# A change to a kernel

A Trainium2 kernel in raw Bass. Each change is traced through the code before it is run; then its result is given, and at the end why.

## The inputs

The reference program's inputs, by name, type and shape:

~~~text
x: float32 [1, 1024, 128]
cond_1024: float32 [1, 128]
ctx_1024: float32 [1, 6404, 128]
L0_xcond_q_mu: float32 [1, 1, 128]
L0_xcond_q_logsig: float32 [1, 1, 128]
L0_xcond_lnkv_g: float32 [128]
L0_xcond_lnkv_b: float32 [128]
L0_xcond_lnq_g: float32 [128]
L0_xcond_lnq_b: float32 [128]
L0_xcond_lnm_g: float32 [128]
L0_xcond_lnm_b: float32 [128]
L0_xcond_lnp_g: float32 [128]
L0_xcond_lnp_b: float32 [128]
L0_xcond_wk: float32 [128, 128]
L0_xcond_bk: float32 [128]
L0_xcond_wv: float32 [128, 128]
L0_xcond_bv: float32 [128]
L0_xcond_wq: float32 [128, 128]
L0_xcond_bq: float32 [128]
L0_xcond_wu: float32 [128, 128]
L0_xcond_bu: float32 [128]
L0_xcond_w1: float32 [128, 128]
L0_xcond_b1: float32 [128]
L0_xcond_w2: float32 [128, 128]
L0_xcond_b2: float32 [128]
L0_ffn_ln1_w: float32 [128]
L0_ffn_ln1_b: float32 [128]
L0_ffn_q_w: float32 [128, 128]
L0_ffn_q_b: float32 [128]
L0_ffn_k_w: float32 [128, 128]
L0_ffn_k_b: float32 [128]
L0_ffn_v_w: float32 [128, 128]
L0_ffn_v_b: float32 [128]
L0_ffn_o_w: float32 [128, 128]
L0_ffn_o_b: float32 [128]
L0_ffn_ln2_w: float32 [128]
L0_ffn_ln2_b: float32 [128]
L0_ffn_router_w: float32 [128, 16]
L0_ffn_fc1_w: float32 [16, 128, 512]
L0_ffn_fc1_b: float32 [16, 512]
L0_ffn_fc2_w: float32 [16, 512, 128]
L0_ffn_fc2_b: float32 [16, 128]
L1_xcond_ln1_w: float32 [128]
L1_xcond_ln1_b: float32 [128]
L1_xcond_ln2_w: float32 [128]
L1_xcond_ln2_b: float32 [128]
L1_xcond_Wq: float32 [1024, 128]
L1_xcond_Wkv: float32 [2048, 128]
L1_xcond_Wo: float32 [128, 1024]
L1_ffn_rW1: float32 [128, 256]
L1_ffn_rb1: float32 [256]
L1_ffn_rW2: float32 [256, 4]
L1_ffn_rb2: float32 [4]
L1_ffn_We1: float32 [4, 128, 512]
L1_ffn_be1: float32 [4, 512]
L1_ffn_We2: float32 [4, 512, 128]
L1_ffn_be2: float32 [4, 128]
~~~

## The kernel

This version passes the check below. Parts that the changes do not touch are left out, as marked.

~~~python
import concourse.bass as bass
from concourse import mybir
from contextlib import ExitStack
F32 = mybir.dt.float32
F32R = mybir.dt.float32r
BF16 = mybir.dt.bfloat16
U32 = mybir.dt.uint32
ALU = mybir.AluOpType
ACT = mybir.ActivationFunctionType
AX = mybir.AxisListType.X
ds = bass.ds
P = 128
D = 128
TOKENS = 1024
TT = TOKENS // P
CTX = 6404
CT = CTX // P
# ... lines 18 to 26 left out
GROUP = 4
# ... lines 28 to 35 left out
KEYS = CTX + TOKENS
STEP = 2 * P
NS = KEYS // STEP
LAST = KEYS - NS * STEP
STEPS = NS + 1
# ... lines 41 to 43 left out
assert CAP == P and REST0 == NS * STEP and LAST == REST and LAST % 2 == 0
# ... lines 45 to 61 left out
    def at(self, n):
        return self.total + n
# ... lines 64 to 67 left out
class Core:
    def __init__(self, nc, ctx):
        self.nc, self.ctx, self.signals, self.names = nc, ctx, {}, 0
        self.ps = ctx.enter_context(nc.psum_tensor("banks", [P, 8, 512], F32))
# ... lines 72 to 79 left out
        at = sum(COL_N[:COLS.index(name)]) + n
# ... lines 81 to 135 left out
def transpose_rows(k, src, dst, gain=None, shift=None):
    turned, kept = k.sig("turned"), k.sig("turned_kept")
    with k.nc.Block() as block:
# ... lines 139 to 151 left out
        def _(act):
# ... lines 153 to 155 left out
            else:
                act.activation(dst[:, 512:1024], k.ps[:, 1, :], ACT.Identity, bias=shift,
                               scale=gain).then_inc(kept.sem, 1)
# ... lines 159 to 189 left out
def split_columns(k, v, bank, bias, scale, whole, high, low):
    keep(k, v, v.tensor_scalar(whole, bank, bias, scale, ALU.add, ALU.mult))
    keep(k, v, v.tensor_copy(high, whole))
    keep(k, v, v.tensor_tensor(low, whole, high.bitcast(F32), ALU.subtract))
def load_context(k, A, rows, rest):
# ... lines 195 to 197 left out
    with k.nc.Block() as block:
# ... lines 199 to 232 left out
        def _(act):
            for n, (piece, parts, a, tiles) in enumerate(pieces):
                act.wait_ge(shifted.sem, shifted.at(n + 1))
                for t in range(tiles):
                    last = act.activation(piece[:, t, :], piece[:, t, :], ACT.Identity,
                                          bias=k.shift[0:parts, a + t:a + t + 1],
                                          scale=k.stat[0:parts, 2, a + t:a + t + 1])
# ... lines 240 to 243 left out
def slot_keys_values(k, rows, rest, k_high, k_low, values):
# ... lines 245 to 250 left out
    with ExitStack() as ctx:
# ... lines 252 to 258 left out
        with nc.Block() as block:
# ... lines 260 to 278 left out
            def early(i):
                return isinstance(i, int) and i < 2
            def first(i):
                return isinstance(i, int) and i == 0
            def turn(pe, i, r, tiles, parts):
                pe.wait_ge(staged_s.sem, staged_s.at(1) + number(i))
                if not first(i):
# ... lines 286 to 291 left out
            def project(pe, i, r, tiles, parts):
                pe.wait_ge(input_s.sem, input_s.at(1) + number(i))
                if not first(i):
# ... lines 295 to 299 left out
                if not first(i):
# ... lines 301 to 348 left out
def value_sum(k, values, vsum):
    summed = k.sig("values_summed")
    with ExitStack() as ctx:
# ... lines 352 to 357 left out
        with k.nc.Block() as block:
            @block.tensor
            def _(pe):
                pe.matmul(k.ps[:, 0, 0:1], part[:], k.ones[:, 0:1], start=True, stop=True).then_inc(summed.sem, 1)
            @block.vector
            def _(v):
                v.wait_ge(summed.sem, summed.at(1))
                keep(k, v, v.tensor_scalar(vsum[:], k.ps[:, 0, 0:1], EPS_ATTN, None, ALU.mult))
        summed.total += 1
def slot_scores_and_updates(k, k_high, k_low, values, q_high, q_low, total, meanwhile):
# ... lines 368 to 371 left out
    RING = 3
    with ExitStack() as ctx:
        key = k.sb("key_tile", [P, RING, 2, P], F32R, ctx=ctx)
        probs = k.sb("slot_probs", [P, RING, TOKENS], ctx=ctx)
        value = k.sb("value_tile", [P, RING, D], ctx=ctx)
        small = k.sb("slot_small", [P, RING, 4], ctx=ctx)
        scores = [k.ps[:, bank:bank + 2, :] for bank in (0, 2, 6)]
        update = k.ps[:, 4:6, :]
        def early(i):
            return isinstance(i, int) and i < RING
# ... lines 382 to 391 left out
        with nc.Block() as block:
            @block.gpsimd
            def _(pool):
# ... lines 395 to 399 left out
                def step(i, r, parts):
# ... lines 401 to 406 left out
                    if not isinstance(i, int) or i + RING <= CT:
                        stage(i + RING, r, REST if isinstance(i, int) and i + RING == CT else P)
# ... lines 409 to 419 left out
            def _(pe):
                def score(i, r):
# ... lines 422 to 424 left out
                    for c in range(2):
                        cols = slice(c * 512, (c + 1) * 512)
                        pe.matmul(scores[r][:, c, :], key[:, r, 0, :], q_high[:, cols], start=True, stop=False)
                        pe.matmul(scores[r][:, c, :], key[:, r, 1, :], q_high[:, cols], start=False, stop=False)
                        last = pe.matmul(scores[r][:, c, :], key[:, r, 0, :], q_low[:, cols], start=False, stop=True)
                    last.then_inc(scores_s.sem, 1)
                def add(i, r, parts):
                    first, final = isinstance(i, int) and i == 0, isinstance(i, int) and i == CT
                    pe.wait_ge(scaled_s.sem, scaled_s.at(1) + i)
                    pe.wait_ge(probs_s.sem, probs_s.at(1) + i)
                    for c in range(2):
                        last = pe.matmul(update[:, c, :], value[0:parts, r, :], probs[0:parts, r, c * 512:(c + 1) * 512],
                                         start=first, stop=final)
                    last.then_inc(update_s.sem, 1)
                def step(i, r, parts):
                    score(i, r)
                    if not isinstance(i, int) or i >= 2:
# ... lines 442 to 446 left out
            def _(v):
                def bound(i, r, parts):
                    v.wait_ge(scores_s.sem, scores_s.at(1) + i)
                    v.reduce_max(small[0:parts, r, 0:1], scores[r][0:parts].rearrange("p b c -> p (b c)"),
# ... lines 451 to 459 left out
                def count(i, r, parts):
                    v.wait_ge(recip_s.sem, recip_s.at(1) + i)
                    v.wait_ge(total_s.sem, total_s.at(1) + i)
                    v.scalar_tensor_tensor(out=total[0:parts], in0=probs[0:parts, r, :], scalar=small[0:parts, r, 3:4],
                                           in1=total[0:parts], op0=ALU.mult, op1=ALU.add).then_inc(total_s.sem, 1)
                def step(i, r, parts):
                    if isinstance(i, int) and i == 0:
                        bound(i, r, parts)
                        return
                    before = tile_before(i, r)
                    invert(*before, P)
                    bound(i, r, parts)
                    count(*before, P)
# ... lines 473 to 478 left out
            def _(act):
                def step(i, r, parts):
# ... lines 481 to 484 left out
                    act.activation(probs[0:parts, r, :], scores[r][0:parts].rearrange("p b c -> p (b c)"), ACT.Exp,
                                   bias=small[0:parts, r, 1:2], scale=SLOT_SCALE,
# ... lines 487 to 492 left out
def slot_normalise(k, total, vsum, update, inverse):
    summed, updated = k.sig("total_summed"), k.sig("update_taken")
    with k.nc.Block() as block:
        @block.tensor
        def _(pe):
            for t in range(TT):
                last = pe.matmul(k.ps[:, 0, t:t + 1], total[:, t * P:(t + 1) * P], k.ones[:, 0:1], start=True, stop=True)
            last.then_inc(summed.sem, 1)
# ... lines 501 to 506 left out
        def _(v):
            v.wait_ge(summed.sem, summed.at(1))
            keep(k, v, v.tensor_scalar(inverse[:], k.ps[:, 0, 0:TT], CTX * EPS_ATTN, None, ALU.add))
            keep(k, v, v.reciprocal(inverse[:], inverse[:]))
    summed.total += 1
# ... lines 512 to 531 left out
def slot_attention(k, A, whole=True):
    with ExitStack() as ctx:
# ... lines 534 to 555 left out
        with k.nc.Block() as block:
            @block.scalar
            def _(act):
                act.activation(sigma[:], k.row("L0_xcond_q_logsig"), ACT.Exp).then_inc(exp_s.sem, 1)
# ... lines 560 to 598 left out
def causal_attention(k, xaT, values, context, sent):
    nc = k.nc
    parts = nc.dram_tensor("query_key_parts", [4, P, TOKENS], F32, kind="Internal").ap()
    S = {name: k.sig("causal_" + name) for name in (
        "parted", "loaded_even", "loaded_odd", "cleared", "fill", "peak", "peaked", "negated", "turned", "shift", "score", "expd",
        "added", "kept", "back", "inverted", "context", "grouped")}
    LOADED, LOADS = ("loaded_even", "loaded_odd"), 6 * 16
    def inc(name, instruction):
        instruction.then_inc(S[name].sem, 1)
    def wait(engine, name, n):
        if n > 0:
            engine.wait_ge(S[name].sem, S[name].at(n))
    zeroed, keys_cleared = k.sig("experts_zeroed"), k.sig("causal_keys_cleared")
    with ExitStack() as ctx:
# ... lines 613 to 615 left out
        with ExitStack() as inner:
            whole = k.sb("split_whole", [P, TOKENS], ctx=inner)
            split = k.sb("split_parts", [P, 4, TOKENS], F32R, ctx=inner)
            for n, (w, b, scale) in enumerate((("L0_ffn_q_w", "L0_ffn_q_b", float(HD0) ** -0.5),
                                               ("L0_ffn_k_w", "L0_ffn_k_b", 1.0))):
                def take(v, half, bank):
                    cols = slice(half * 512, (half + 1) * 512)
                    split_columns(k, v, bank, k.col(b), scale, whole[:, cols], split[:, 2 * n, cols],
# ... lines 624 to 645 left out
        probs = k.sb("causal_probs", [P, 2, GROUP, TOKENS], ctx=ctx)
# ... lines 647 to 682 left out
        def load(sp, g):
            r = g % 2
            wait(sp, "score", NP * (g - 1))
# ... lines 686 to 711 left out
        def score(pe, g, n):
# ... lines 713 to 716 left out
            wait(pe, "expd", NP * g + n - 1)
# ... lines 718 to 721 left out
            inc("score", last)
        def add(pe, g, j):
            wait(pe, "expd", NP * g + until[j + 1])
# ... lines 725 to 727 left out
            for a, b in pieces(j * P, TOKENS):
                for h in range(GROUP):
                    last = pe.matmul(out[32 * h:32 * h + 32, a // 512, a % 512:(b - 1) % 512 + 1],
                                     value[:, j, g % 2, 32 * h:32 * h + 32], probs[:, j % 2, h, a - j * P:b - j * P],
                                     start=j == 0, stop=j == (3 if a < 512 else TT - 1))
            inc("added", last)
        def tensor_group(pe, g):
            after = None if g == NG - 1 else 0 if g is None else g + 1
            behind = 0 if g is None else BEHIND
            for n in range(NP + behind):
                if g is not None and n < NP:
                    score(pe, g, n)
# ... lines 740 to 766 left out
        def scalar_group(act, g):
            after = None if g == NG - 1 else 0 if g is None else g + 1
            behind = 0 if g is None else BEHIND
            for n in range(NP + behind):
                if g is not None and n < NP:
                    j, h, a, b = for_probs[n]
                    wait(act, "score", NP * g + n + 1)
                    if h == 0 and a == 0:
                        wait(act, "added", TT * g + max(j - 1, 0))
                    inc("expd", act.activation(probs[:, j % 2, h, a:b], spread[:, 2 + n % 2, 0:b - a], ACT.Exp))
# ... lines 777 to 834 left out
def route(k, xt, xtT, router, weights, scatter, gather):
    nc = k.nc
    with ExitStack() as ctx:
# ... lines 838 to 842 left out
        probs = sb("router_probs", [P, TT, E0])
        total = sb("router_total", [P, TT, 1])
        chosen = sb("chosen", [P, TT, 2 * E0])
        before = sb("chosen_before", [P, TT + 1, 2 * E0])
# ... lines 847 to 855 left out
        with nc.Block() as block:
# ... lines 857 to 873 left out
            def _(v):
# ... lines 875 to 880 left out
                keep(k, v, v.tensor_tensor(probs[:], logits[:], best[:, :, 0:1].to_broadcast([P, TT, E0]),
# ... lines 882 to 884 left out
        with nc.Block() as block:
            @block.scalar
            def _(act):
                act.activation(probs[:], probs[:], ACT.Exp).then_inc(exp_s.sem, 1)
            @block.vector
            def _(v):
# ... lines 891 to 894 left out
                keep(k, v, v.memset(before[:, 0, :], 0.0))
                for t in range(TT):
                    keep(k, v, v.tensor_tensor(before[:, t + 1, :], before[:, t, :], chosen[:, t, :], ALU.add))
                keep(k, v, v.tensor_tensor(before[:, 0:TT, E0:2 * E0], before[:, 0:TT, E0:2 * E0],
                                           before[:, TT:TT + 1, 0:E0].to_broadcast([P, TT, E0]), ALU.add))
                v.wait_ge(exp_s.sem, exp_s.at(1))
                keep(k, v, v.reduce_sum(total[:].squeeze(2), probs[:], axis=AX))
                keep(k, v, v.reciprocal(total[:], total[:]))
                keep(k, v, v.tensor_tensor(probs[:], probs[:], total[:].to_broadcast([P, TT, E0]), ALU.mult))
        exp_s.total += 1
        with nc.Block() as block:
            @block.tensor
            def _(pe):
                pe.matmul(k.ps[:, 1, 0:TT * 2 * E0], upper[:], chosen[:].rearrange("p t e -> p (t e)"), start=True,
                          stop=False)
                pe.matmul(k.ps[:, 1, 0:TT * 2 * E0], k.ones[:], before[:, 0:TT, :].rearrange("p t e -> p (t e)"),
                          start=False, stop=True).then_inc(ready.sem, 1)
            @block.vector
            def _(v):
# ... lines 914 to 924 left out
                for n in range(2):
                    keep(k, v, v.tensor_tensor(product[:, :, n * E0:(n + 1) * E0], probs[:],
# ... lines 927 to 942 left out
def sixteen_experts(k, A, xt, weights, scatter, gather, sent, back):
    nc = k.nc
    got = nc.dram_tensor("experts_out", [E0 * CAP, D], F32, kind="Internal").ap()
    RING = 4
    S = {name: k.sig("expert_" + name) for name in (
        "sent", "rows", "biases", "bias_scaled", "turned", "input", "up", "gelu", "down", "scaled", "stored", "back")}
    LOADED = [k.sig(f"expert_loaded_{r}") for r in range(RING)]
    with ExitStack() as ctx:
# ... lines 951 to 989 left out
        def early(e):
            return isinstance(e, int) and e < 2
# ... lines 992 to 1002 left out
        def tensor_step(pe, e, r, q):
            if isinstance(e, int):
# ... lines 1005 to 1013 left out
            if not (isinstance(e, int) and e == 0):
# ... lines 1015 to 1127 left out
def dense_experts(k, A):
    nc = k.nc
    S = {name: k.sig("dense_" + name) for name in (
        "loaded", "router_up", "router_gelu", "router_down", "up", "gelu", "down", "added", "counted")}
    with ExitStack() as ctx:
# ... lines 1133 to 1146 left out
        probs = sb("dense_probs", [P, TT, E1])
# ... lines 1148 to 1153 left out
        with nc.Block() as block:
# ... lines 1155 to 1163 left out
            def _(pool):
                pool.iota(expert[:], [[1, E1]], base=0, channel_multiplier=0,
                          allow_small_or_imprecise_dtypes=True).then_inc(S["counted"].sem, 1)
        with nc.Block() as block:
# ... lines 1168 to 1186 left out
            def _(v):
# ... lines 1188 to 1196 left out
                keep(k, v, v.tensor_tensor(probs[:], logits[:, :, 0:E1], best[:, :, 0:1].to_broadcast([P, TT, E1]),
# ... lines 1198 to 1202 left out
        with nc.Block() as block:
            @block.scalar
            def _(act):
                act.activation(probs[:], probs[:], ACT.Exp).then_inc(S["counted"].sem, 1)
            @block.vector
            def _(v):
                v.wait_ge(S["counted"].sem, 2)
                keep(k, v, v.reduce_sum(total[:].squeeze(2), probs[:], axis=AX))
                keep(k, v, v.reciprocal(total[:], total[:]))
                keep(k, v, v.tensor_tensor(probs[:], probs[:], total[:].to_broadcast([P, TT, E1]), ALU.mult))
                keep(k, v, v.tensor_tensor(probs[:], probs[:], chosen[:, 0], ALU.mult))
        with nc.Block() as block:
            @block.tensor
            def _(pe):
                for t in range(TT):
                    pe.transpose(k.ps[0:E1, t // 4, t % 4 * P:(t % 4 + 1) * P], probs[:, t, :],
# ... lines 1219 to 1227 left out
        with nc.Block() as block:
# ... lines 1229 to 1266 left out
            def _(v):
                for e in range(E1):
                    for t in range(TT):
# ... lines 1270 to 1272 left out
                        v.scalar_tensor_tensor(out=k.x[:, t, :],
                                               in0=k.ps[:, 4 + 2 * (e % 2) + t // 4, t % 4 * P:(t % 4 + 1) * P],
                                               scalar=probs[:, t, e:e + 1], in1=k.x[:, t, :], op0=ALU.mult,
# ... lines 1276 to 1291 left out
def perceiver_attention(k, A, rows):
    nc = k.nc
    S = {name: k.sig(name) for name in (
        "weights", "staged", "vsource", "kproj", "khigh", "klow", "vproj", "vready", "vodd",
        "score", "expd", "pv", "counted", "fill", "peak", "qproj", "qhigh", "qlow", "klaid", "peaked", "shifted",
        "shift_row", "folded", "denominators", "inverted", "evacuated", "output", "summed")}
    rate = {"klaid": 1, "staged": 2, "kproj": 1, "khigh": 1, "klow": 1, "vready": 1, "score": 4, "expd": 4, "pv": 2,
            "counted": 2, "fill": 4, "peak": 4}
    of_rest = {"fill": 1, "peak": 1}
    per = {name: n * NS + of_rest.get(name, n) for name, n in rate.items()}
    with ExitStack() as ctx:
# ... lines 1303 to 1312 left out
        probs = k.sb("probs", [P, 4, 512], ctx=ctx)
# ... lines 1314 to 1322 left out
        scores = k.ps[:, 0:2, :]
# ... lines 1324 to 1330 left out
        with nc.Block() as block:
            @block.vector
            def _(v):
# ... lines 1334 to 1341 left out
                v.memset(value_odd[:, NS, :], 0.0).then_inc(cleared.sem, 1)
                v.memset(value_rest[:], 0.0).then_inc(cleared.sem, 1)
                v.wait_ge(cleared.sem, cleared.at(10))
                v.sem_inc(S["score"].sem, 4)
        cleared.total += 10
        S["score"].total += 4
        def at(name, h, j, n):
            return S[name].at(n) + h * per[name] + j * rate[name]
        def inc(name, instruction, n=1):
            instruction.then_inc(S[name].sem, n)
        def wait(engine, name, value):
            if not isinstance(value, int) or value > 0:
                engine.wait_ge(S[name].sem, value)
        def width(j):
            return (LAST if isinstance(j, int) and j == NS else STEP)
        def stage_keys(pool, h, hp, j, r):
            wait(pool, "score", at("score", h, j, -4))
            for rows_, tile in ((slice(0, P), key_a), (slice(0, HD1), key_b)):
                inc("staged", pool.tensor_copy(tile[rows_, r, :], keys[hp][rows_, ds(j * STEP, STEP)]))
        def stage_odd_value(pool, h, j, r):
            wait(pool, "pv", at("pv", h, j, -2))
            inc("vready", pool.tensor_copy(value[:, r].rearrange("p a d -> p (a d)"),
                                           value_odd[:, ds(j, 1), :].squeeze(1)))
        def stage_source(act, pair, j, r):
            w = width(j)
            wait(act, "vproj", S["vproj"].at(-1) + pair * STEPS + j)
            inc("vsource", act.activation(source[:, r, 0:w], k.zT[:, ds(j * STEP, w)], ACT.Copy))
        def keep_values(act, pair, h, j, r):
            wait(act, "vproj", S["vproj"].at(1) + pair * STEPS + j)
            wait(act, "pv", at("pv", h, j, -2))
            if width(j) == LAST:
                inc("vready", act.activation(value_rest[0:LAST, :], vbank[0:LAST, 0:HD1], ACT.Copy))
                inc("vodd", act.activation(value_odd[0:LAST, NS, 0:HD1], vbank[0:LAST, HD1:P], ACT.Copy))
                return
            made = vbank[:, 0:2 * P].rearrange("p (a h d) -> p a h d", a=2, h=2)
            inc("vready", act.activation(value[:, r], made[:, :, 0, :], ACT.Copy))
            inc("vodd", act.activation(value_odd[:, ds(j, 1), :].rearrange("p o (a d) -> p (o a) d", a=2),
                                       made[:, :, 1, :], ACT.Copy))
        def make_values(pe, pair, j, r):
            rows_ = min(width(j), P)
            wait(pe, "vsource", S["vsource"].at(1) + pair * STEPS + j)
            wait(pe, "vodd", S["vodd"].at(0) + pair * STEPS + j)
            for a in range(width(j) // rows_ if rows_ == P else 1):
                last = pe.matmul(vbank[0:rows_, a * P:(a + 1) * P], source[:, r, a * rows_:(a + 1) * rows_], wv[:],
                                 start=True, stop=True)
            inc("vproj", last)
        def score_unit(pe, hp, r, keys_, bank, c):
            cols = slice(c * 512, (c + 1) * 512)
            rows_ = slice(0, keys_.stop - keys_.start)
            pe.matmul(scores[rows_, bank, :], key_a[:, r, keys_], q_a[hp][:, cols], start=True, stop=False)
            return pe.matmul(scores[rows_, bank, :], key_b[:, r, keys_], q_b[hp][:, cols], start=False, stop=True)
        def make_scores(pe, h, hp, j, r, c):
            if c == 0:
                wait(pe, "staged", at("staged", h, j, 2))
            for a in range(2):
                wait(pe, "expd", at("expd", h, j, 2 * c + a - 1))
                inc("score", score_unit(pe, hp, r, slice(a * P, (a + 1) * P), a, c))
        def make_rest_scores(pe, h, hp):
            wait(pe, "staged", at("staged", h, NS, 2))
            for c in range(2):
                wait(pe, "expd", at("expd", h, NS, c - 1))
                inc("score", score_unit(pe, hp, NS % 2, slice(0, LAST), c, c), 2)
        def add_products(pe, h, j, r, c, start, last_step):
            wait(pe, "vready", at("vready", h, j, 1))
            wait(pe, "expd", at("expd", h, j, 2 * c + 2))
            for a in range(2):
                last = pe.matmul(out[a * HD1:(a + 1) * HD1, c, :], value[:, r, a, :], probs[:, 2 * c + a, :],
                                 start=start, stop=last_step and a != c)
            inc("pv", last)
        def add_rest_products(pe, h, hp):
            wait(pe, "vready", at("vready", h, NS, 1))
            wait(pe, "expd", at("expd", h, NS, 4))
            values = value[:, NS % 2, 0, :] if hp else value_rest[:]
            for c in range(2):
                last = pe.matmul(out[c * HD1:(c + 1) * HD1, c, :], values, probs[:, 2 * c, :], start=False, stop=True)
            inc("pv", last, 2)
        def fill_peaks(pe, kp, g, gp, j, part):
            if part == 0 and gp == 0:
                wait(pe, "klaid", at("klaid", kp, j, 1))
            for b in range(2):
                wait(pe, "peak", at("peak", g, j, max(0, b - 1) if first_fill(j, part) else 2 * part + b - 1))
                for n in range(2):
                    t = 4 * part + 2 * b + n
                    last = pe.matmul(fills[:, b, n * STEP:(n + 1) * STEP], q_a[gp][:, t * P:(t + 1) * P],
                                     keys[gp][:, ds(j * STEP, STEP)], start=True, stop=True)
                inc("fill", last)
        def first_fill(j, part):
            return isinstance(j, int) and j == 0 and part == 0
        def fill_rest_peaks(pe, kp, g, gp):
            if gp == 0:
                wait(pe, "klaid", at("klaid", kp, NS, 1))
            wait(pe, "peak", at("peak", g, NS, -1))
            for t in range(TT):
                last = pe.matmul(fills[:, 0, t * LAST:(t + 1) * LAST], q_a[gp][:, t * P:(t + 1) * P],
                                 keys[gp][:, REST0:KEYS], start=True, stop=True)
            inc("fill", last)
        def make_keys(pe, kp, j):
            w = width(j)
            wait(pe, "khigh", at("khigh", kp, j, 0))
            wait(pe, "klow", at("klow", kp, j, 0))
            inc("kproj", pe.matmul(kbank[:, 0:w], wk[:], k.zT[:, ds(j * STEP, w)], start=True, stop=True))
        def keep_high_keys(act, kp, j):
            w = width(j)
            wait(act, "kproj", at("kproj", kp, j, 1))
            wait(act, "klow", at("klow", kp, j, 0))
            inc("khigh", act.activation(pair_keys[:, 0, 0:w], kbank[:, 0:w], ACT.Copy))
        def keep_low_keys(v, kp, j):
            w = width(j)
            wait(v, "khigh", at("khigh", kp, j, 1))
            wait(v, "klaid", at("klaid", kp, j, 0))
            inc("klow", v.tensor_tensor(pair_keys[:, 1, 0:w], kbank[:, 0:w], pair_keys[:, 0, 0:w].bitcast(F32),
                                        ALU.subtract))
        def lay_keys(act, kp, j):
            w = width(j)
            wait(act, "klow", at("klow", kp, j, 1))
            for n in range(2):
                for part in range(2):
                    last = act.activation(keys[n][halves[part], ds(j * STEP, w)],
                                          pair_keys[halves[n], part, 0:w].bitcast(F32), ACT.Copy)
            inc("klaid", last)
        def tensor_step(pe, pair, kp, h, hp, g, gp, j, r, first, before):
            if h is not None:
                make_scores(pe, h, hp, j, r, 0)
                if first and before:
                    share_of_rows(pe, h - 1, 1 - hp)
                if first:
                    make_scores(pe, h, hp, j, r, 1)
                if first and before:
                    sum_exponentials(pe, h - 1)
                if first and hp == 0:
                    if g is not None or before:
                        wait(pe, "qlow", S["qlow"].at(1) + (h + 1 if g is not None else h))
                    make_values(pe, pair, 0, 0)
            if first and g is not None:
                if before:
                    wait(pe, "inverted", S["inverted"].at(0) + h)
                wait(pe, "qlow", S["qlow"].at(1) + g)
            if g is not None and gp == 0:
                make_keys(pe, kp, j)
            if not first:
# ... lines 1482 to 1488 stand in the diff
                if first and before:
# ... lines 1490 to 1499 stand in the diff
            if h is not None:
                if hp == 0 and not first:
                    stage_source(act, pair, j + 1, 1 - r)
                exponentials(act, h, j, 0)
                if hp == 0 and first:
                    keep_values(act, pair, h, 0, 0)
# ... lines 1506 to 1526 stand in the diff
                wait(act, "pv", at("pv", h, NS, c - 1))
                wait(act, "counted", at("counted", h, NS, c - 1))
                inc("expd", act.activation(probs[0:LAST, 2 * c, :], scores[0:LAST, c, :], ACT.Exp, scale=1.0 / 8.0), 2)
        def vector_step(v, kp, h, hp, g, gp, j, r, first, before):
            if first and h is not None:
                if before:
                    wait(v, "folded", S["folded"].at(0) + h)
                    wait(v, "denominators", S["denominators"].at(0) + h)
                    inc("inverted", v.reciprocal(inverse[:], kbank[:, 0:TT]))
                count(v, h, j, 0, first)
            if g is not None:
# ... lines 1538 to 1552 stand in the diff
            wait(v, "fill", at("fill", g, j, f + 1))
            inc("peak", v.reduce_max(peaks[:, 2 * f:2 * f + 2, ds(j, 1)].rearrange("p t o -> p (t o)"),
                                     fills[:, f % 2, :].rearrange("p (n w) -> p n w", n=2), axis=AX))
        def count(v, h, j, c, first):
            wait(v, "expd", at("expd", h, j, 2 * c + 2))
            units = slice(2 * c, 2 * c + 2)
            if first:
                inc("counted", v.tensor_copy(total[:, units, :], probs[:, units, :]))
            else:
                wait(v, "counted", at("counted", h, j, c - 1))
                inc("counted", v.tensor_tensor(total[:, units, :], total[:, units, :], probs[:, units, :], ALU.add))
        def load_weights(sp, tile, name, n):
# ... lines 1565 to 1570 stand in the diff
            if g is not None and gp == 0:
                make_keys(pe, kp, NS)
            if h is not None:
                add_products(pe, h, NS - 1, (NS - 1) % 2, 1, False, True)
            if g is not None:
                fill_rest_peaks(pe, kp, g, gp)
            if h is not None:
                add_rest_products(pe, h, hp)
            if after:
                if gp == 0:
                    wait(pe, "klow", at("klow", kp, NS, 1))
                if before:
                    wait(pe, "inverted", S["inverted"].at(0) + h)
                if h is not None and hp == 0:
                    wait(pe, "vodd", S["vodd"].at(STEPS) + pair * STEPS)
                tensor_queries(pe, hp_of(gp), weights)
            if g is not None:
                wait(pe, "peaked", S["peaked"].at(2) + g * 2)
                for t in range(TT):
                    last = pe.transpose(fills[0:65, t // 4, t % 4 * P:(t % 4 + 1) * P], peak[:, t:t + 65], k.ident[:])
                inc("shifted", last)
                wait(pe, "shift_row", S["shift_row"].at(1) + g)
        def hp_of(gp):
            return 1 - gp
        def tensor_queries(pe, slot, weights):
            wait(pe, "weights", weights)
            for c in range(2):
                last = pe.matmul(between[:, c, :], wq[:, slot, :], latents[:, c * 512:(c + 1) * 512], start=True,
                                 stop=True)
            inc("qproj", last)
        def scalar_queries(act, h, hp):
            wait(act, "qproj", S["qproj"].at(1) + h)
            inc("qhigh", act.activation(q_a[hp][:].rearrange("p (b c) -> p b c", b=2), between, ACT.Copy))
        def vector_queries(v, h, hp):
            wait(v, "qhigh", S["qhigh"].at(1) + h)
            inc("qlow", v.tensor_tensor(q_b[hp][0:HD1, :].rearrange("p (b c) -> p b c", b=2), between[0:HD1],
                                        q_a[hp][0:HD1, :].rearrange("p (b c) -> p b c", b=2).bitcast(F32),
                                        ALU.subtract))
        def scalar_between(act, kp, h, hp, g, gp, after):
            if g is not None and gp == 0:
                keep_high_keys(act, kp, NS)
            if h is not None:
                rest_exponentials(act, h)
            if g is not None and gp == 0:
                lay_keys(act, kp, NS)
            if h is not None:
                wait(act, "pv", at("pv", h, NS, 2))
                wait(act, "output", S["output"].at(0) + h)
                inc("evacuated", act.activation(head[:], out, ACT.Copy))
            if g is not None and gp == 0:
                stage_source(act, kp, 0, 0)
                stage_source(act, kp, 1, 1)
            if after:
                scalar_queries(act, g + 1, hp_of(gp))
            if g is not None:
                wait(act, "shifted", S["shifted"].at(1) + g)
                inc("shift_row", act.activation(q_b[gp][64:65, :], fills[64:65].rearrange("p b c -> p (b c)"),
# ... lines 1628 to 1634 stand in the diff
            if h is not None:
                wait(v, "expd", at("expd", h, NS, 4))
                wait(v, "counted", at("counted", h, NS, 0))
                some = total[0:LAST].rearrange("p (c a) q -> p c a q", a=2)[:, :, 0, :]
                inc("counted", v.tensor_tensor(some, some, probs[0:LAST].rearrange("p (c a) q -> p c a q", a=2)[:, :, 0, :],
                                               ALU.add), 2)
            if g is not None:
                wait(v, "fill", at("fill", g, NS, 1))
                inc("peak", v.reduce_max(peaks[:, :, NS:NS + 1].rearrange("p t o -> p (t o)"),
                                         fills[:, 0, 0:TT * LAST].rearrange("p (t w) -> p t w", w=LAST), axis=AX))
                wait(v, "peak", at("peak", g, NS, 1))
                inc("peaked", v.reduce_max(peak[:, 64:64 + TT], peaks[:], axis=AX))
                wait(v, "peaked", S["peaked"].at(1) + g * 2)
                inc("peaked", v.tensor_scalar(peak[:, 64:64 + TT], peak[:, 64:64 + TT], -1.0, None, ALU.mult))
            if h is not None:
                wait(v, "counted", at("counted", h, NS, 2))
                half = total[:].rearrange("p (c a) q -> p c a q", a=2)
                inc("folded", v.tensor_tensor(half[:, :, 0, :], half[:, :, 0, :], half[:, :, 1, :], ALU.add))
            if after:
                vector_queries(v, g + 1, hp_of(gp))
        def sum_exponentials(pe, h):
            wait(pe, "folded", S["folded"].at(1) + h)
            wait(pe, "qlow", S["qlow"].at(min(h + 3, H1)) if isinstance(h, int) else S["qlow"].at(3) + h)
            for t in range(TT):
                last = pe.matmul(kbank[:, t:t + 1], total[:, t // 4 * 2, t % 4 * P:(t % 4 + 1) * P], k.ones[:, 0:1],
                                 start=True, stop=True)
            inc("denominators", last)
        def share_of_rows(pe, h, hp):
            wait(pe, "evacuated", S["evacuated"].at(1) + h)
            for t in range(TT):
                last = pe.matmul(fills[:, t // 4, t % 4 * P:(t % 4 + 1) * P],
                                 head[:, t // 4, t % 4 * P:(t % 4 + 1) * P], wo[:, hp, :], start=True, stop=True)
            inc("output", last)
        def add_rows(v, h):
            wait(v, "output", S["output"].at(1) + h)
            wait(v, "inverted", S["inverted"].at(1) + h)
            wait(v, "summed", S["summed"].at(0) + h)
            for t in range(TT):
                last = v.scalar_tensor_tensor(rows[:, t, :], fills[:, t // 4, t % 4 * P:(t % 4 + 1) * P],
                                              inverse[:, t:t + 1], rows[:, t, :], ALU.mult, ALU.add)
            inc("summed", last)
        PEELED = 3
        LOOPS = (H1 - 1 - PEELED) // 2
        WEIGHTS_FIRST, WEIGHTS_HEAD = 5 * 16, 3 * 16
        def run(engine, head_part):
            head_part(engine, None, None, 1, 0, 0, True, False)
            head_part(engine, 0, 0, 0, 1, 1, True, False)
            with engine.Fori(0, LOOPS) as i:
                head_part(engine, i, i * 2 + 1, 1, i * 2 + 2, 0, True, True)
                head_part(engine, i + 1, i * 2 + 2, 0, i * 2 + 3, 1, True, True)
            for h in range(H1 - PEELED, H1):
                g = h + 1 if h + 1 < H1 else None
                head_part(engine, h // 2, h, h % 2, g, 1 - h % 2, h + 2 < H1, True)
        def next_pair(pair):
            return 0 if pair is None else pair + 1
        def steps(engine, step):
            step(0, 0, True)
            step(1, 1, False)
            with engine.Fori(1, NS // 2) as m:
                step(m * 2, 0, False)
                step(m * 2 + 1, 1, False)
            step(NS - 1, 0, False)
        with nc.Block() as block:
            @block.sync
            def _(sp):
                def part(sp, pair, h, hp, g, gp, after, before):
                    if h is None:
                        load_weights(sp, wk[:], "wk", 0)
                        for n in range(2):
                            load_weights(sp, wq[:, n, :], "wq", n)
                        load_weights(sp, wo[:, 0, :], "wo", 0)
                        load_weights(sp, wv[:], "wv", 0)
                        return
                    if g is None:
                        return
                    if before:
                        wait(sp, "output", S["output"].at(0) + h)
                    else:
                        wait(sp, "kproj", at("kproj", 0, NS, 1))
                    if after:
# ... lines 1715 to 1718 left out
                    elif after:
# ... lines 1720 to 1722 left out
            def _(pool):
                def part(pool, pair, h, hp, g, gp, after, before):
                    if h is None:
                        return
                    with pool.Fori(0, STEPS // 2) as m:
                        wait(pool, "klaid", at("klaid", pair, NS, 1))
# ... lines 1729 to 1736 left out
            def _(pe):
                def part(pe, pair, h, hp, g, gp, after, before):
# ... lines 1739 to 1743 left out
                    steps(pe, lambda j, r, first: tensor_step(pe, pair, next_pair(pair), h, hp, g, gp, j, r, first, before))
                    tensor_between(pe, pair, next_pair(pair), h, hp, g, gp, after, before, weights)
# ... lines 1746 to 1750 left out
            def _(act):
                def part(act, pair, h, hp, g, gp, after, before):
                    if h is None:
                        scalar_queries(act, 0, 0)
                    steps(act, lambda j, r, first: scalar_step(act, pair, next_pair(pair), h, hp, g, gp, j, r, first))
# ... lines 1756 to 1758 left out
            def _(v):
                def part(v, pair, h, hp, g, gp, after, before):
                    if h is None:
                        vector_queries(v, 0, 0)
                    steps(v, lambda j, r, first: vector_step(v, next_pair(pair), h, hp, g, gp, j, r, first, before))
# ... lines 1764 to 1770 left out
        for name, n in (("folded", H1), ("denominators", H1), ("inverted", H1), ("evacuated", H1), ("output", H1), ("summed", H1)):
# ... lines 1772 to 1842 left out
~~~

## The check

Each version is built for the chip and then run in the instruction-level simulator with its race detector on. The run must end, and the outputs must be finite and agree with the reference within bounds. A version can fail by a data race, a semaphore race, a deadlock, NaN or inf, wrong values, a read of memory that it has not written, or a refusal by the build. The simulator fills memory that was never written with NaN and refuses most reads of bytes that still belong to an earlier tile.

## Change 1, to the kernel above

~~~diff
--- before.py
+++ after.py
@@ -1482,7 +1482,9 @@
                 if h is not None:
                     add_products(pe, h, j - 1, 1 - r, 1, isinstance(j, int) and j == 1, False)
                 if g is not None:
-                    fill_peaks(pe, kp, g, gp, j - 1, 1)
+                    if gp == 0 and before and isinstance(j, int) and j == 1:
+                        wait(pe, "summed", S["summed"].at(0) + h)
+                    fill_peaks(pe, kp, g, gp, j - 1, 1 - (gp == 0))
             if h is not None:
                 if not first:
                     make_scores(pe, h, hp, j, r, 1)
@@ -1490,10 +1492,12 @@
                     wait(pe, "evacuated", S["evacuated"].at(0) + h)
                 add_products(pe, h, j, r, 0, first, isinstance(j, int) and j == NS - 1)
             if g is not None:
-                if first:
-                    if before:
+                if gp == 1:
+                    if first and before:
                         wait(pe, "summed", S["summed"].at(0) + h)
-                fill_peaks(pe, kp, g, gp, j, 0)
+                    fill_peaks(pe, kp, g, gp, j, 0)
+                elif not first:
+                    fill_peaks(pe, kp, g, gp, j - 1, 1)
             if h is not None and hp == 0:
                 make_values(pe, pair, j + 1, 1 - r)
         def scalar_step(act, pair, kp, h, hp, g, gp, j, r, first):
@@ -1506,21 +1510,18 @@
             if g is not None and gp == 0:
                 keep_high_keys(act, kp, j)
             if h is not None:
-                exponentials_of(act, h, j, 1, 0)
+                exponentials(act, h, j, 1)
             if g is not None and gp == 0:
                 lay_keys(act, kp, j)
             if h is not None:
-                exponentials_of(act, h, j, 1, 1)
                 if hp == 0:
                     keep_values(act, pair, h, j + 1, 1 - r)
         def exponentials(act, h, j, c):
             for a in range(2):
-                exponentials_of(act, h, j, c, a)
-        def exponentials_of(act, h, j, c, a):
-            wait(act, "score", at("score", h, j, 2 * c + a + 1))
-            wait(act, "pv", at("pv", h, j, c - 1))
-            wait(act, "counted", at("counted", h, j, c - 1))
-            inc("expd", act.activation(probs[:, 2 * c + a, :], scores[:, a, :], ACT.Exp, scale=1.0 / 8.0))
+                wait(act, "score", at("score", h, j, 2 * c + a + 1))
+                wait(act, "pv", at("pv", h, j, c - 1))
+                wait(act, "counted", at("counted", h, j, c - 1))
+                inc("expd", act.activation(probs[:, 2 * c + a, :], scores[:, a, :], ACT.Exp, scale=1.0 / 8.0))
         def rest_exponentials(act, h):
             for c in range(2):
                 wait(act, "score", at("score", h, NS, 2 * c + 2))
@@ -1538,15 +1539,18 @@
                 if gp == 0:
                     keep_low_keys(v, kp, j)
                 if not first:
-                    read_peak(v, g, j - 1, 2)
-                    read_peak(v, g, j - 1, 3)
+                    for f in range(2):
+                        read_peak(v, g, j - 1, f + 2 * gp)
             if h is not None and not first:
                 count(v, h, j, 0, first)
             if first and before:
                 add_rows(v, h - 1)
             if g is not None:
-                read_peak(v, g, j, 0)
-                read_peak(v, g, j, 1)
+                for f in range(2):
+                    if gp == 1:
+                        read_peak(v, g, j, f)
+                    elif not first:
+                        read_peak(v, g, j - 1, f + 2)
             if h is not None:
                 count(v, h, j, 1, first)
         def read_peak(v, g, j, f):
@@ -1565,6 +1569,8 @@
             sp.dma_start(tile, A[name][ds(n, 1)].squeeze(0)).then_inc(S["weights"].sem, 16)
         def tensor_between(pe, pair, kp, h, hp, g, gp, after, before, weights):
             if g is not None:
+                if gp == 0:
+                    fill_peaks(pe, kp, g, gp, NS - 1, 0)
                 fill_peaks(pe, kp, g, gp, NS - 1, 1)
             if h is not None:
                 make_rest_scores(pe, h, hp)
@@ -1628,7 +1634,7 @@
                                                 ACT.Copy))
         def vector_between(v, kp, h, hp, g, gp, after):
             if g is not None:
-                for f in range(2, 4):
+                for f in range(2 * gp, 4):
                     read_peak(v, g, NS - 1, f)
                 if gp == 0:
                     keep_low_keys(v, kp, NS)
~~~

### Trace

1. Hunks in order.
 a. `tensor_step`, not-first block: for gp 0 the slot now fills part 0 of step j-1 (`1 - (gp == 0)`), with the `summed` wait at j == 1. Touches the two `fills` banks, `keys[0]`, `fill`, `peak`, `klaid`, `summed`.
 b. `tensor_step`, later block: gp 1 keeps the fill of j, part 0; gp 0 fills j-1, part 1, except on the first step.
 c. `scalar_step`: both c=1 exponentials now precede `lay_keys`. `exponentials_of` is folded back into `exponentials`. Touches `scores`, `probs`, `keys`, `expd`, `klaid`.
 d. `vector_step`: for gp 0 the peaks of j-1 are read as f=0,1 and then f=2,3.
 e. `tensor_between`: gp 0 adds part 0 of NS-1.
 f. `vector_between`: gp 0 reads f=0..3 of NS-1.

2. Constants: KEYS = 7428, STEP = 256, NS = 29, LAST = 4. `steps` runs j = 0, 1, then m = 1..13 giving j = 2..27, then j = 28. `run` pairs gp 0 with hp 1, or with h None at the start, and gp 1 with hp 0. The gp 1 path keeps its order: j-1 part 1, then j part 0. Its vector side reads `f + 2 * gp` = 2,3 of j-1, then f = 0,1 of j. Its `vector_between` range is 2..3, as before.

3. Are all gp 0 fills made once and in order? Step 0 makes none. Step 1 makes (0,0) and (0,1). Step 28 makes (27,0) and (27,1). `tensor_between` makes (28,0) and (28,1). That is 29 × 4 = 116 increments of `fill`, plus one from `fill_rest_peaks`: 117, matching `per["fill"]` = 4·29 + 1. The vector side reads f=0..3 of j=0..27 in steps 1..28 and f=0..3 of 28 in `vector_between`. Adding the rest read gives 117 for `peak` as well. Both sequences run in the same order.

4. Can a fill overwrite a bank that is still being read? Part 0 of j ≥ 1 waits for `peak` 4j-1 at b=0. That is the read of (j-1, f=2), the last reader of bank 0. At b=1 it waits for 4j, the read of f=3 in bank 1. Part 1 waits for 4j+1 and 4j+2, the reads of f=0 and f=1. For (0,0), `first_fill` is still true because j-1 is the integer 0, so both banks wait for all 117·g earlier peaks. `fill_rest_peaks` waits for 4·29-1 = 115, which is f=2 of 28, and writes bank 0 only. Closed by `wait(pe, "peak", ...)`.

5. Does moving the `summed` wait expose the `fills` banks? `share_of_rows(pe, h - 1)` writes them on the first step. `add_rows(v, h - 1)` reads them on vector step 0 and raises `summed` to h. The first gp 0 fill is now in step 1, directly behind `wait(pe, "summed", S["summed"].at(0) + h)`. No fill of this g comes earlier. With h None, `before` is False, so `h` is not used in arithmetic and no earlier rows occupy the banks. The earlier transposes and the ACT read of `fills` are covered by the `shift_row` wait that ends `tensor_between`. Every later fill stands behind the wait on the same PE stream.

6. Are the keys written before a fill reads them? With gp 0, part 0 waits for `klaid` at (kp, j, 1), evaluated with the shifted j. Step 1 waits for `lay_keys(0)`, and `tensor_between` waits for `lay_keys(28)`. Part 1 follows behind that wait in program order on PE. A fill of j-1 can overlap `lay_keys(j)`, but the column ranges differ: at j = 28, reads cover 6912..7167 and writes cover 7168..7423. `lay_keys(NS)` writes 7424..7427, clear of the j=28 read.

7. Can `lay_keys` overwrite `keys[1]` while head h still stages from it? `stage_keys` reads `keys[hp]` at j and then increments `staged`. `make_scores` at c=0 waits for `staged`, and the exponentials wait for the resulting `score`. `lay_keys(j)` now follows both c=1 exponentials, whose waits are at `score` 4j+3 and 4j+4. The write is therefore ordered after the pool read with at least the earlier strength.

8. Does the ACT reorder close a cycle with PE? Taking gp 0, step j: PE issues scores c=0, `make_keys(j)`, products (j-1, c=1), fill (j-1,0), scores c=1, products (j,0), fill (j-1,1). ACT issues exponentials c=0, high keys j, exponentials c=1, `lay_keys(j)`. Exponentials c=1 need scores c=1, which sit behind fill (j-1,0). That fill needs `lay_keys(j-1)`, from the previous ACT step, and not `lay_keys(j)`. So the longer ACT order does not feed itself. Had the fill been of j, this would have been a cycle.

9. Vector in the same step: `keep_low_keys(j)`, reads (j-1, 0..1), count c=0, reads (j-1, 2..3), count c=1. `keep_low_keys(j)` needs `khigh(j)`, after exponentials c=0, and `klaid` of j-1, whose `lay_keys(j-1)` needs `klow(j-1)` from the previous vector step. Reads (j-1, 0..1) need PE's first fill. That fill waits for `peak` 4(j-1)-1 and 4(j-1), raised in vector step j-1. PE's fill (j-1,1) needs reads f=0,1, which precede count c=0. Reads (j-1, 2..3) come after count c=0, which needs `expd` 4j+2 from ACT's c=0 and, through `counted`, vector's own count (j-1, c=0). Count c=1 needs `expd` 4j+4, where ACT waits for `pv` at (j,0), meaning products (j-1, c=1), and for `counted` at (j,0), meaning count (j-1, c=1). Both are earlier.

10. First step with `before`: vector waits for `denominators` before count (0,0). PE reaches `sum_exponentials` after scores (0,1), which need only `expd` from exponentials (0,0). The reciprocal then releases PE's `inverted` wait, and `make_keys(0)` follows. ACT keeps the high keys, runs exponentials (0,1), then `lay_keys(0)` with `klow(0)` from vector. Vector's `add_rows` needs `output`, issued before `sum_exponentials`. Count (0,1) needs `expd` 4, now issued before `lay_keys`. No circular wait appears.

11. Boundary for gp 0: vector step 28 ends with count (28,1), needing `expd` that ACT issues in step 28 without the between fills. PE then makes fill (28,0), needing reads (27, 2..3) from vector step 28. Fill (28,1) needs reads (28, 0..1), the first entries of `vector_between`. Rest scores and `make_keys(NS)` follow, and vector's `keep_low_keys(NS)` comes after the four reads. ACT's `keep_high_keys(NS)` waits for `kproj` from that `make_keys`. The chain is acyclic.

12. Do PE's accumulators or ACT's buffers change meaning? The fills are start=True, stop=True groups in disjoint 256-column halves of a bank, and nothing is accumulated across them. `pair_keys` is rewritten by ACT only after `lay_keys` in its own stream; the Trainium skill's PSUM page gives ScalarE a strict FIFO queue. The low half is guarded explicitly by `klaid`. `scores` and `probs` keep the same `expd`, `pv` and `counted` waits, with the two exponentials only made adjacent.

13. For h None, step 0 makes and lays keys 0, and step 1 fills from them with q waited through `qlow` on the first step. `peak` at zero is skipped or already met. The drained last head has g None, and every changed fill or read stands under `g is not None`. Operands keep their forms, with `ds(j - 1, ...)` already used for part 1 before. No tile is added.

14. Forecast: the shift by one step is carried through consistently on PE, ACT and vector, including the epilogue. The riskiest new access is the fill of (0,0) in step 1 over banks just read by `add_rows`; the moved `summed` wait closes it. A deadlock through later `lay_keys` is the other danger, and step 8 closes it because the fill needs only `klaid` of j-1. A pass is expected.

Verdict before the run: it passes the check (chance of passing: 94 in 100).

### Result

The version failed with a data race.

~~~text
RaceCondition: Single-core race (core 0)
WRITE(pair_keys_93) without proper synchronization with prior op READ(pair_keys_93) which is Activation instruction #539, but this WRITE is only synchronized with Activation instructions through #538.
Prior Instruction I-9859 : ACT Activation wait:S[klow]>=1 out=[dt.float32r@keys_91_set:[[7680, 64], [1, 256]]] in=[dt.float32@pair_keys_93_set:[[512, 64], [1, 256]], 0, 1, 0] func=ActivationFunctionType.Copy 
Current Instruction I-9865 : ACT Activation wait:S[klow]>=1 out=[dt.float32r@pair_keys_93_set:[[512, 128], [1, 256]]] in=[dt.float32@banks_set+3072:[[4096, 128], [1, 256]], 0, 1, 0] func=ActivationFunctionType.Copy  update:S[khigh]++1
~~~

## Trying a fix

The message puts the read at ACT #539, the first copy of `lay_keys(0)`, and the write at `keep_high_keys` for j = 1, ordered only through #538. Step 12 relied on ACT's own stream, which does not order completion. Before the change, PE's fill (0,0) waited for `klaid` 1 ahead of `make_keys(1)`, so the `kproj` wait carried that order to ACT. Hunks a and b delay the fill, and with it the `klaid` wait, to step 1, behind `make_keys(1)`. The remaining `klow` 1 precedes `lay_keys(0)`. The repair must make each high-half write wait for j lays of this pair. The writer, `keep_high_keys`, covers every j and the next pair's first step, and keeps PE's shifted fill. The low-half writer, `keep_low_keys`, already has this wait.

~~~diff
--- before.py
+++ after.py
@@ -1444,4 +1444,5 @@
             w = width(j)
             wait(act, "kproj", at("kproj", kp, j, 1))
+            wait(act, "klaid", at("klaid", kp, j, 0))
             wait(act, "klow", at("klow", kp, j, 0))
             inc("khigh", act.activation(pair_keys[:, 0, 0:w], kbank[:, 0:w], ACT.Copy))
~~~

`klaid` rises on the last copy of `lay_keys`, once per step and 30 times per pair, so the new count covers all reads of step j-1 and nothing later. ACT has already issued those copies, whose `klow` does not depend on the new write, so no cycle arises. It also orders successive `klaid` increments. What remains is a second race that relied on the earlier PE wait; the printed readers of `keys` and banks show none. Chance of passing: 90 in 100.

The patched version passed the check.

The run confirms that the added `klaid` wait removes the reported race and brings no deadlock; the patched version was not run on a chip. The patch cures the reported fault: ACT now waits for its own earlier copies, and PE's shifted fills stay where change 1 put them. The try's words that ACT's stream "does not order completion" are too broad: `klaid` rises only on the last of the four copies, and its count covers all four because the check counts ACT's instructions in order, "through" a number. What the stream alone does not give the check is that an earlier copy is complete before a later write starts. At j = 0 and j = NS, PE's earlier waits already gave this order. The same wait in `make_keys` would also carry it, through `kproj`.

## Why change 1 failed

The rule that decides comes from the message: a write by a ScalarE (ACT) instruction needs synchronization with a prior read of the same bytes even when that read is ScalarE's own. In the passing kernel `fill_peaks(pe, kp, g, gp, j, 0)` stood in step j, so PE held the `klaid` wait before `make_keys` of j+1.

Whether a chip is harmed is not settled. The Trainium skill calls ScalarE's queue strict FIFO, but the stale data it measured between two instructions of VectorE, or of ScalarE, came from reads after writes, not from this write after a read.

The trace in hindsight. Step 12 went wrong: it took the queue order of ScalarE for completion of the earlier reads. It also noted that the low half is guarded explicitly by `klaid`, without asking why the high half, with only `kproj` and `klow`, had been safe.

Step 6 held the needed fact: the fill's `klaid` wait had shifted by one step. It checked only the `keys` columns that this wait protects for PE, not what PE's later `make_keys` passes on to ACT. Step 8 even lists `make_keys(j)` ahead of fill (j-1,0). Following `kproj` of j=1 backwards from that list reaches `khigh` and `klow` of 0 but never `klaid` of 0, which exposes the missing order.

The counts in steps 3 and 4 (117 for `fill` and `peak`, 115 for the rest fill) recount correctly, and the patched version leaves them as they are.

To carry over. When a change delays an instruction that holds a wait, list what later increments of that engine had been proving to others through it. For each rewritten buffer, trace the writer's waits back to the last reader's completion, even when both are on one engine.
